# A hand-synchronised five-engine kernel for embedding gather, two-layer CIN with split float32r matmuls, and the top MLP

A Trainium2 kernel in raw Bass, reviewed for correctness before it was run.

## The reference

~~~python
import numpy as np
import jax
import jax.numpy as jnp
def _softmax(x, axis=-1):
    return jax.nn.softmax(x, axis=axis)
def _gelu(x):
    return jax.nn.gelu(x, approximate=True)
def _silu(x):
    return jax.nn.silu(x)
def _sigmoid(x):
    return jax.nn.sigmoid(x)
def _layernorm(x, axis=-1, eps=1e-05):
    m = jnp.mean(x, axis=axis, keepdims=True)
    v = jnp.var(x, axis=axis, keepdims=True)
    return (x - m) / jnp.sqrt(v + eps)
def _scatter_add(tgt, idx, src, axis=0):
    return tgt.at[idx].add(src)
def _segment_sum(src, seg, n):
    return jax.ops.segment_sum(src, seg, n)
kernel_name = 'mk_dlrm_tower_d1_rec_r8_8f3510'
def setup_inputs(seed: int=0):
    np.random.seed(seed)
    _w = jnp.asarray
    def _rec_inputs():
        import jax
        import jax.numpy as jnp
        _tk = jax.random.key(seed)
        dense_ctx = jax.random.normal(jax.random.fold_in(_tk, 190), (1024, 16), jnp.float32)
        ids = jnp.stack([jax.random.randint(jax.random.fold_in(_tk, 200 + f), (1024,), 0, v, jnp.int32) for f, v in enumerate([1000, 125000, 125000, 12500, 12500, 1000, 1000, 1250, 12500, 12500, 12500, 1000, 12500, 1000, 1000, 12500, 125000, 1250, 125000, 1250, 1250, 12500, 1000, 12500, 1000, 1250, 125000, 1000, 125000, 1250, 1250, 1250])], axis=1)
        tbl_0 = 0.05 * jax.random.normal(jax.random.fold_in(_tk, 500 + 0), (1000, 32), jnp.float32)
        tbl_1 = 0.05 * jax.random.normal(jax.random.fold_in(_tk, 500 + 1), (125000, 32), jnp.float32)
        tbl_2 = 0.05 * jax.random.normal(jax.random.fold_in(_tk, 500 + 2), (125000, 32), jnp.float32)
        tbl_3 = 0.05 * jax.random.normal(jax.random.fold_in(_tk, 500 + 3), (12500, 32), jnp.float32)
        tbl_4 = 0.05 * jax.random.normal(jax.random.fold_in(_tk, 500 + 4), (12500, 32), jnp.float32)
        tbl_5 = 0.05 * jax.random.normal(jax.random.fold_in(_tk, 500 + 5), (1000, 32), jnp.float32)
        tbl_6 = 0.05 * jax.random.normal(jax.random.fold_in(_tk, 500 + 6), (1000, 32), jnp.float32)
        tbl_7 = 0.05 * jax.random.normal(jax.random.fold_in(_tk, 500 + 7), (1250, 32), jnp.float32)
        tbl_8 = 0.05 * jax.random.normal(jax.random.fold_in(_tk, 500 + 8), (12500, 32), jnp.float32)
        tbl_9 = 0.05 * jax.random.normal(jax.random.fold_in(_tk, 500 + 9), (12500, 32), jnp.float32)
        tbl_10 = 0.05 * jax.random.normal(jax.random.fold_in(_tk, 500 + 10), (12500, 32), jnp.float32)
        tbl_11 = 0.05 * jax.random.normal(jax.random.fold_in(_tk, 500 + 11), (1000, 32), jnp.float32)
        tbl_12 = 0.05 * jax.random.normal(jax.random.fold_in(_tk, 500 + 12), (12500, 32), jnp.float32)
        tbl_13 = 0.05 * jax.random.normal(jax.random.fold_in(_tk, 500 + 13), (1000, 32), jnp.float32)
        tbl_14 = 0.05 * jax.random.normal(jax.random.fold_in(_tk, 500 + 14), (1000, 32), jnp.float32)
        tbl_15 = 0.05 * jax.random.normal(jax.random.fold_in(_tk, 500 + 15), (12500, 32), jnp.float32)
        tbl_16 = 0.05 * jax.random.normal(jax.random.fold_in(_tk, 500 + 16), (125000, 32), jnp.float32)
        tbl_17 = 0.05 * jax.random.normal(jax.random.fold_in(_tk, 500 + 17), (1250, 32), jnp.float32)
        tbl_18 = 0.05 * jax.random.normal(jax.random.fold_in(_tk, 500 + 18), (125000, 32), jnp.float32)
        tbl_19 = 0.05 * jax.random.normal(jax.random.fold_in(_tk, 500 + 19), (1250, 32), jnp.float32)
        tbl_20 = 0.05 * jax.random.normal(jax.random.fold_in(_tk, 500 + 20), (1250, 32), jnp.float32)
        tbl_21 = 0.05 * jax.random.normal(jax.random.fold_in(_tk, 500 + 21), (12500, 32), jnp.float32)
        tbl_22 = 0.05 * jax.random.normal(jax.random.fold_in(_tk, 500 + 22), (1000, 32), jnp.float32)
        tbl_23 = 0.05 * jax.random.normal(jax.random.fold_in(_tk, 500 + 23), (12500, 32), jnp.float32)
        tbl_24 = 0.05 * jax.random.normal(jax.random.fold_in(_tk, 500 + 24), (1000, 32), jnp.float32)
        tbl_25 = 0.05 * jax.random.normal(jax.random.fold_in(_tk, 500 + 25), (1250, 32), jnp.float32)
        tbl_26 = 0.05 * jax.random.normal(jax.random.fold_in(_tk, 500 + 26), (125000, 32), jnp.float32)
        tbl_27 = 0.05 * jax.random.normal(jax.random.fold_in(_tk, 500 + 27), (1000, 32), jnp.float32)
        tbl_28 = 0.05 * jax.random.normal(jax.random.fold_in(_tk, 500 + 28), (125000, 32), jnp.float32)
        tbl_29 = 0.05 * jax.random.normal(jax.random.fold_in(_tk, 500 + 29), (1250, 32), jnp.float32)
        tbl_30 = 0.05 * jax.random.normal(jax.random.fold_in(_tk, 500 + 30), (1250, 32), jnp.float32)
        tbl_31 = 0.05 * jax.random.normal(jax.random.fold_in(_tk, 500 + 31), (1250, 32), jnp.float32)
        _rk = jax.random.fold_in(_tk, 7)
        W_top1 = 0.0606339 * jax.random.normal(jax.random.fold_in(_tk, 801), (272, 512), jnp.float32)
        W_top2 = 0.0441942 * jax.random.normal(jax.random.fold_in(_tk, 802), (512, 256), jnp.float32)
        W_top3 = 0.0625 * jax.random.normal(jax.random.fold_in(_tk, 803), (256, 1), jnp.float32)
        b_top1 = jnp.zeros((512,), jnp.float32)
        b_top2 = jnp.zeros((256,), jnp.float32)
        return (dense_ctx, ids, tbl_0, tbl_1, tbl_2, tbl_3, tbl_4, tbl_5, tbl_6, tbl_7, tbl_8, tbl_9, tbl_10, tbl_11, tbl_12, tbl_13, tbl_14, tbl_15, tbl_16, tbl_17, tbl_18, tbl_19, tbl_20, tbl_21, tbl_22, tbl_23, tbl_24, tbl_25, tbl_26, tbl_27, tbl_28, tbl_29, tbl_30, tbl_31, W_top1, b_top1, W_top2, b_top2, W_top3)
    dense_ctx, ids, tbl_0, tbl_1, tbl_2, tbl_3, tbl_4, tbl_5, tbl_6, tbl_7, tbl_8, tbl_9, tbl_10, tbl_11, tbl_12, tbl_13, tbl_14, tbl_15, tbl_16, tbl_17, tbl_18, tbl_19, tbl_20, tbl_21, tbl_22, tbl_23, tbl_24, tbl_25, tbl_26, tbl_27, tbl_28, tbl_29, tbl_30, tbl_31, W_top1, b_top1, W_top2, b_top2, W_top3 = _rec_inputs()
    def _L0_rec_setup():
        import jax, jax.numpy as jnp
        import numpy as np
        B, F, D = (512, 32, 32)
        LAYER_SIZE = [128, 128]
        def _cin_forward(inputs, filters):
            x0 = inputs
            prev = inputs
            outs = []
            for W in filters:
                z = jnp.einsum('bhd,bmd->bhmd', x0, prev)
                b, h, m, d = z.shape
                z = z.reshape(b, h * m, d)
                cur = jnp.einsum('bpd,pn->bnd', z, W[0])
                cur = jax.nn.relu(cur)
                prev = cur
                outs.append(cur)
            result = jnp.concatenate(outs, axis=1)
            return jnp.sum(result, axis=-1)
        key = jax.random.key(seed)
        k1, k2, k3 = jax.random.split(key, 3)
        inputs = jax.random.normal(k1, (B, F, D), dtype=jnp.float32)
        field_nums = [F] + LAYER_SIZE
        filter_0 = jax.random.normal(k2, (1, field_nums[0] * field_nums[0], field_nums[1]), dtype=jnp.float32) * 0.05
        filter_1 = jax.random.normal(k3, (1, field_nums[0] * field_nums[1], field_nums[2]), dtype=jnp.float32) * 0.05
        return {'inputs': inputs, 'filter_0': filter_0, 'filter_1': filter_1}
    _L0_rec_all = _L0_rec_setup()
    _L0_rec_in = {k: v for k, v in _L0_rec_all.items() if k in ('filter_0', 'filter_1')}
    del _L0_rec_all
    return {'dense_ctx': dense_ctx, 'ids': ids, 'tbl_0': tbl_0, 'tbl_1': tbl_1, 'tbl_2': tbl_2, 'tbl_3': tbl_3, 'tbl_4': tbl_4, 'tbl_5': tbl_5, 'tbl_6': tbl_6, 'tbl_7': tbl_7, 'tbl_8': tbl_8, 'tbl_9': tbl_9, 'tbl_10': tbl_10, 'tbl_11': tbl_11, 'tbl_12': tbl_12, 'tbl_13': tbl_13, 'tbl_14': tbl_14, 'tbl_15': tbl_15, 'tbl_16': tbl_16, 'tbl_17': tbl_17, 'tbl_18': tbl_18, 'tbl_19': tbl_19, 'tbl_20': tbl_20, 'tbl_21': tbl_21, 'tbl_22': tbl_22, 'tbl_23': tbl_23, 'tbl_24': tbl_24, 'tbl_25': tbl_25, 'tbl_26': tbl_26, 'tbl_27': tbl_27, 'tbl_28': tbl_28, 'tbl_29': tbl_29, 'tbl_30': tbl_30, 'tbl_31': tbl_31, 'W_top1': W_top1, 'b_top1': b_top1, 'W_top2': W_top2, 'b_top2': b_top2, 'W_top3': W_top3, 'L0_rec_filter_0': _L0_rec_in['filter_0'], 'L0_rec_filter_1': _L0_rec_in['filter_1']}
def reference(dense_ctx, ids, tbl_0, tbl_1, tbl_2, tbl_3, tbl_4, tbl_5, tbl_6, tbl_7, tbl_8, tbl_9, tbl_10, tbl_11, tbl_12, tbl_13, tbl_14, tbl_15, tbl_16, tbl_17, tbl_18, tbl_19, tbl_20, tbl_21, tbl_22, tbl_23, tbl_24, tbl_25, tbl_26, tbl_27, tbl_28, tbl_29, tbl_30, tbl_31, W_top1, b_top1, W_top2, b_top2, W_top3, L0_rec_filter_0, L0_rec_filter_1):
    import jax
    import jax.numpy as jnp
    def _L0_rec_ref(inputs, filter_0, filter_1):
        import jax, jax.numpy as jnp
        import numpy as np
        B, F, D = (512, 32, 32)
        LAYER_SIZE = [128, 128]
        def _cin_forward(inputs, filters):
            x0 = inputs
            prev = inputs
            outs = []
            for W in filters:
                z = jnp.einsum('bhd,bmd->bhmd', x0, prev)
                b, h, m, d = z.shape
                z = z.reshape(b, h * m, d)
                cur = jnp.einsum('bpd,pn->bnd', z, W[0])
                cur = jax.nn.relu(cur)
                prev = cur
                outs.append(cur)
            result = jnp.concatenate(outs, axis=1)
            return jnp.sum(result, axis=-1)
        return _cin_forward(inputs, (filter_0, filter_1))
    e = jnp.stack([tbl_0[ids[:, 0]], tbl_1[ids[:, 1]], tbl_2[ids[:, 2]], tbl_3[ids[:, 3]], tbl_4[ids[:, 4]], tbl_5[ids[:, 5]], tbl_6[ids[:, 6]], tbl_7[ids[:, 7]], tbl_8[ids[:, 8]], tbl_9[ids[:, 9]], tbl_10[ids[:, 10]], tbl_11[ids[:, 11]], tbl_12[ids[:, 12]], tbl_13[ids[:, 13]], tbl_14[ids[:, 14]], tbl_15[ids[:, 15]], tbl_16[ids[:, 16]], tbl_17[ids[:, 17]], tbl_18[ids[:, 18]], tbl_19[ids[:, 19]], tbl_20[ids[:, 20]], tbl_21[ids[:, 21]], tbl_22[ids[:, 22]], tbl_23[ids[:, 23]], tbl_24[ids[:, 24]], tbl_25[ids[:, 25]], tbl_26[ids[:, 26]], tbl_27[ids[:, 27]], tbl_28[ids[:, 28]], tbl_29[ids[:, 29]], tbl_30[ids[:, 30]], tbl_31[ids[:, 31]]], axis=1)
    z = _L0_rec_ref(e, L0_rec_filter_0, L0_rec_filter_1)
    z = z.reshape(z.shape[0], -1)
    h = jnp.concatenate([z, dense_ctx], axis=1)
    h = jnp.maximum(h @ W_top1 + b_top1, 0.0)
    h = jnp.maximum(h @ W_top2 + b_top2, 0.0)
    y = h @ W_top3
    return y
_drawn_inputs = setup_inputs
def setup_inputs(seed=0):
    import zlib
    import numpy as np
    out = dict(_drawn_inputs(seed))
    spreads = {'b_top1': (0.0, 0.436), 'b_top2': (0.0, 0.416)}
    factors = {'tbl_0': 5.874,
     'tbl_1': 5.859,
     'tbl_2': 5.757,
     'tbl_3': 6.459,
     'tbl_4': 5.963,
     'tbl_5': 5.876,
     'tbl_6': 5.927,
     'tbl_7': 6.349,
     'tbl_8': 6.111,
     'tbl_9': 6.174,
     'tbl_10': 5.87,
     'tbl_11': 6.1,
     'tbl_12': 6.003,
     'tbl_13': 6.163,
     'tbl_14': 6.194,
     'tbl_15': 6.115,
     'tbl_16': 6.37,
     'tbl_17': 5.883,
     'tbl_18': 6.292,
     'tbl_19': 6.345,
     'tbl_20': 5.719,
     'tbl_21': 5.934,
     'tbl_22': 6.022,
     'tbl_23': 6.109,
     'tbl_24': 5.938,
     'tbl_25': 6.03,
     'tbl_26': 6.076,
     'tbl_27': 6.408,
     'tbl_28': 5.881,
     'tbl_29': 6.151,
     'tbl_30': 6.176,
     'tbl_31': 5.885,
     'L0_rec_filter_1': 8.0}
    for name, (base, spread) in spreads.items():
        noise = np.random.default_rng([zlib.crc32(name.encode()), seed]).standard_normal(out[name].shape)
        drawn = base * np.exp(spread * noise) if base else spread * noise
        out[name] = jnp.asarray(drawn.astype(out[name].dtype))
    for name, factor in factors.items():
        out[name] = (out[name] * factor).astype(out[name].dtype)
    return out
~~~

## The kernel

A first version; none has passed the check yet.

The kernel gathers 32 embedding fields per group of 128 rows and transposes them into 512-column chunks. It runs both CIN layers as float32r matmuls on high and low parts, so that three cheap passes give near-fp32 results. Layer 0 uses the symmetry of the field pairs, with 16 shifts plus one half-weight shift. A software pipeline of 18 steps per chunk spreads the work over PE, ACT, DVE and Pool under explicit semaphores, and an fp32 three-layer tower follows.

~~~python
from contextlib import ExitStack
import numpy as np
import concourse.bass as bass
from concourse import mybir
ALU = mybir.AluOpType
ACT = mybir.ActivationFunctionType
AX = mybir.AxisListType
F32 = mybir.dt.float32
F32R = mybir.dt.float32r
I32 = mybir.dt.int32
P = 128
B, F, D, N = 1024, 32, 32, 128
GROUPS = B // P
CPG = 8
DPC = D // CPG
COLS = DPC * P
CHUNKS = GROUPS * CPG
LAST = CHUNKS - 1
TILES0 = 4
DENSE, H1, H2 = 16, 512, 256
PAIRS = F // 2
HALF = PAIRS // 2
PER = 2 + PAIRS
HEAD = 2 + HALF
STEPS = CHUNKS * PER
AHEAD = 4
DELTA = 2
SPREADS, PRODS, HIS, LOS = 2, 4, 6, 4
DVE_SUBS = (1, 4, 6, 9, 12, 14, 17)
def place(s):
    if s < 2:
        return s
    if s < HEAD:
        return s + PER - HEAD
    k, j = divmod(s - HEAD, PER)
    return j + 2 if k == LAST else j
def decode(s):
    j = place(s)
    k = -1 if s < HEAD else (s - HEAD) // PER
    if j < 2:
        return 0, k + 1, j
    if j < 2 + HALF:
        return 1, k, j - 2 + HALF
    return 1, k + 1, j - 2 - HALF
def on_dve(s):
    return place(s) in DVE_SUBS
DVE_PER = len(DVE_SUBS)
POOL_PER = PER - DVE_PER
DVE_BEFORE = [0]
for _s in range(STEPS):
    DVE_BEFORE.append(DVE_BEFORE[-1] + on_dve(_s))
def dve_before(s):
    return DVE_BEFORE[s]
def pool_before(s):
    return s - DVE_BEFORE[s]
def last_step(chunk):
    return HEAD + PER * chunk + (1 if chunk < LAST else -1) + HALF
def build(nc, tables, ids, w0a, w0b, w1, consts, dense_t, wt1, wt1d, wt2, wt3, bt1, bt2, out):
    with ExitStack() as ctx:
        def sb(name, shape, dt=F32):
            return ctx.enter_context(nc.sbuf_tensor(name, shape, dt))
        def sem(name):
            return ctx.enter_context(nc.semaphore(name))
        spread = ctx.enter_context(nc.psum_tensor("spread", [P, SPREADS, 2, COLS], F32))
        acc1 = ctx.enter_context(nc.psum_tensor("acc1", [P, 2, COLS], F32))
        acc0 = ctx.enter_context(nc.psum_tensor("acc0", [P, COLS], F32))
        misc = ctx.enter_context(nc.psum_tensor("misc", [P, COLS], F32))
        prod = sb("prod", [P, PRODS, 2, COLS])
        hi = sb("hi", [P, HIS, 2, COLS], F32R)
        lo = sb("lo", [P, LOS, 2, COLS], F32R)
        f1h = sb("f1h", [P, F, N], F32R)
        f1l = sb("f1l", [P, F, N], F32R)
        f0h = sb("f0h", [P, TILES0, N], F32R)
        f0l = sb("f0l", [P, TILES0, N], F32R)
        f16 = sb("f16", [P, N], F32R)
        pick = sb("pick", [P, F, P], F32R)
        shift = sb("shift", [P, 6, P], F32R)
        ident = sb("ident", [P, P])
        ids_sb = sb("ids_sb", [P, GROUPS, F], I32)
        ids_now = sb("ids_now", [P, F], I32)
        rows = sb("rows", [P, F, D])
        emb = sb("emb", [P, 2 * CPG, DPC, 2 * F], F32R)
        stage = sb("stage", [P, DPC, 2, 2 * F])
        est = sb("est", [P, 2, COLS], F32R)
        e4 = sb("e4", [P, COLS])
        c0 = sb("c0", [P, 2, COLS])
        p16 = sb("p16", [P, COLS])
        x16 = sb("x16", [P, COLS], F32R)
        zacc = sb("zacc", [P, 2, GROUPS, COLS])
        zsum = sb("zsum", [P, 2, B])
        wt1_sb = sb("wt1_sb", [P, 2, H1])
        wt1d_sb = sb("wt1d_sb", [DENSE, H1])
        wt2_sb = sb("wt2_sb", [P, H1 // P, H2])
        wt3_sb = sb("wt3_sb", [P, H2 // P])
        bt1_sb = sb("bt1_sb", [P, H1 // P])
        bt2_sb = sb("bt2_sb", [P, H2 // P])
        dense_sb = sb("dense_sb", [DENSE, B])
        raw = zacc[:].rearrange("p a g c -> p (a g c)")
        w1_raw = raw[:, 0:F * N].rearrange("p (h n) -> p h n", n=N)
        at = F * N
        w0a_raw = raw[:, at:at + 5 * N].rearrange("p (t n) -> p t n", n=N)
        at += 5 * N
        w0b_raw = raw[:, at:at + 4 * N].rearrange("p (t n) -> p t n", n=N)
        at += 4 * N
        pick_raw = raw[:, at:at + F]
        at += F
        shift_raw = raw[:, at:at + 6 * P].rearrange("p (t n) -> p t n", n=P)
        ring = prod[:].rearrange("p a b c -> p (a b c)")
        h1 = ring[:, 0:4 * 512].rearrange("p (m c) -> p m c", c=512)
        h2 = ring[:, 4 * 512:6 * 512].rearrange("p (m c) -> p m c", c=512)
        y_sb = ring[0:1, 6 * 512:8 * 512]
        ids_in, f1_in, f0_in, const_in, tower_in = (
            sem(x) for x in ("ids_in", "f1_in", "f0_in", "const_in", "tower_in"))
        split_hi, f0_sum, split_lo, consts_ready, cleared = (
            sem(x) for x in ("split_hi", "f0_sum", "split_lo", "consts_ready", "cleared"))
        ids_ready, gathered, emb_hi, emb_ready = (
            sem(x) for x in ("ids_ready", "gathered", "emb_hi", "emb_ready"))
        staged, turned, est_ready, e4_spread, e4_ready = (
            sem(x) for x in ("staged", "turned", "est_ready", "e4_spread", "e4_ready"))
        spread_ready, prod_ready, hi_ready, lo_pool, lo_dve, step_done = (
            sem(x) for x in ("spread_ready", "prod_ready", "hi_ready", "lo_pool", "lo_dve", "step_done"))
        s16_spread, p16_ready, x16_hi, x16_ready, acc0_done, c0_ready = (
            sem(x) for x in ("s16_spread", "p16_ready", "x16_hi", "x16_ready", "acc0_done", "c0_ready"))
        z0_added, z1_added, z_ready = (sem(x) for x in ("z0_added", "z1_added", "z_ready"))
        h1_sum, h1_ready, h2_sum, h2_ready, y_sum, y_ready, stored = (
            sem(x) for x in ("h1_sum", "h1_ready", "h2_sum", "h2_ready", "y_sum", "y_ready", "stored"))
        def two(ap):
            return ap.unsqueeze(1).to_broadcast([P, 2, COLS])
        block = ctx.enter_context(nc.Block())
        @block.sync
        def _(sp):
            sp.dma_start(ids_sb[:], ids.rearrange("(g p) f -> p g f", p=P)).then_inc(ids_in, 16)
            sp.dma_start(raw[:, F * N + 9 * N:F * N + 9 * N + F + 6 * P],
                         consts[:, 0:F + 6 * P]).then_inc(const_in, 16)
            sp.dma_start(ident[:], consts[:, F + 6 * P:]).then_inc(const_in, 16)
            sp.dma_start(w0a_raw, w0a).then_inc(f0_in, 16)
            sp.dma_start(w0b_raw, w0b).then_inc(f0_in, 16)
            sp.dma_start(w1_raw, w1).then_inc(f1_in, 16)
            sp.dma_start(wt1_sb[:], wt1.rearrange("(t p) n -> p t n", p=P)).then_inc(tower_in, 16)
            sp.dma_start(wt1d_sb[:], wt1d).then_inc(tower_in, 16)
            sp.dma_start(wt2_sb[:], wt2.rearrange("(t p) n -> p t n", p=P)).then_inc(tower_in, 16)
            sp.dma_start(wt3_sb[:], wt3).then_inc(tower_in, 16)
            sp.dma_start(bt1_sb[:], bt1).then_inc(tower_in, 16)
            sp.dma_start(bt2_sb[:], bt2).then_inc(tower_in, 16)
            sp.dma_start(dense_sb[:], dense_t).then_inc(tower_in, 16)
            sp.wait_ge(y_ready, 2)
            sp.dma_start(out.unsqueeze(0), y_sb).then_inc(stored, 16)
            sp.wait_ge(stored, 16)
        @block.gpsimd
        def _(pool):
            def load_ids(g):
                nc.gpsimd.tensor_copy(ids_now[:], ids_sb[:, g, :] if isinstance(g, int)
                                      else ids_sb[:, bass.ds(g, 1), :].rearrange("p a f -> p (a f)")
                                      ).then_inc(ids_ready, 1)
                pool.wait_ge(ids_ready, g + 1)
            def gather(f):
                nc.gpsimd.indirect_dma_start(
                    rows[:, f, :], None, tables[f],
                    bass.IndirectOffsetOnAxis(ap=ids_now[:, f:f + 1], axis=0)).then_inc(gathered, 16)
            def split_rows(g, parity, first=False):
                pool.wait_ge(gathered, (g + 1) * (16 * F))
                if not first:
                    pool.wait_ge(staged, (g - 1) * CPG)
                src = rows[:].rearrange("p f d -> p d f")
                if isinstance(parity, int):
                    half = emb[:, CPG * parity:CPG * (parity + 1), :, :]
                else:
                    half = emb[:, bass.ds(parity * CPG, CPG), :, :]
                half = half.rearrange("p c d x -> p (c d) x")
                nc.gpsimd.tensor_copy(half[:, :, 0:F], src).then_inc(emb_hi, 1)
                pool.wait_ge(emb_hi, g + 1)
                nc.gpsimd.tensor_tensor(half[:, :, F:2 * F], src, half[:, :, 0:F].bitcast(F32),
                                        ALU.subtract).then_inc(emb_ready, 1)
                pool.wait_ge(emb_ready, g + 1)
            def sub(s, base=None, per=0):
                def n(rate, const):
                    return const if base is None else base * (rate * per) + const
                pool.wait_ge(hi_ready, n(PER, s + 1))
                if s >= LOS:
                    pool.wait_ge(step_done, n(PER, s + 1 - LOS))
                nc.gpsimd.tensor_tensor(lo[:, s % LOS], prod[:, s % PRODS],
                                        hi[:, s % HIS].bitcast(F32), ALU.subtract).then_inc(lo_pool, 1)
            def iteration(k, fields, base=None, per=0):
                js = range(HALF if k == LAST else PER)
                mine = [s for s in (HEAD + k * PER + j for j in js) if not on_dve(s)]
                for i, s in enumerate(mine):
                    sub(s, base, per)
                    for f in fields[len(fields) * i // len(mine):len(fields) * (i + 1) // len(mine)]:
                        gather(f)
            pool.wait_ge(ids_in, 16)
            load_ids(0)
            for f in range(F):
                gather(f)
            split_rows(0, 0, first=True)
            load_ids(1)
            for s in range(HEAD):
                if not on_dve(s):
                    sub(s)
            for k in range(6):
                iteration(k, range(6 * k, min(6 * k + 6, F)))
            split_rows(1, 1, first=True)
            with pool.Fori(0, GROUPS - 2) as i:
                load_ids(i + 2)
                for m in range(CPG):
                    fields = range(5 * m, min(5 * m + 5, F))
                    iteration(6 + m, fields, i, CPG)
                split_rows(i + 2, i % 2)
            for k in range(6 + CPG * (GROUPS - 2), CHUNKS):
                iteration(k, range(0))
        @block.scalar
        def _(act):
            def stage_chunk(c, ring_at, group):
                act.wait_ge(emb_ready, group + 1)
                if not (isinstance(c, int) and c == 0):
                    act.wait_ge(turned, c)
                src = emb[:].bitcast(F32).rearrange("p a d x -> p (a d x)")
                size = DPC * 2 * F
                src = (src[:, bass.ds(ring_at * size, size)] if not isinstance(ring_at, int)
                       else src[:, ring_at * size:(ring_at + 1) * size])
                src = src.rearrange("p (d x) -> p d x", d=DPC)
                nc.scalar.activation(stage[:], src.unsqueeze(2).to_broadcast([P, DPC, 2, 2 * F]),
                                     ACT.Copy).then_inc(staged, 1)
            def store_est(c, parity):
                act.wait_ge(turned, c + 1)
                nc.scalar.activation(est[:, parity], misc[:], ACT.Copy).then_inc(est_ready, 1)
            def store_e4(c):
                act.wait_ge(e4_spread, c + 1)
                nc.scalar.activation(e4[:], misc[:], ACT.Copy).then_inc(e4_ready, 1)
            def round_16(c):
                act.wait_ge(p16_ready, c + 1)
                if not (isinstance(c, int) and c == 0):
                    act.wait_ge(acc0_done, c)
                nc.scalar.activation(x16[:], p16[:], ACT.Copy).then_inc(x16_hi, 1)
            def relu_c0(c, parity, used=None):
                act.wait_ge(acc0_done, c + 1)
                if used is not None:
                    act.wait_ge(prod_ready, used)
                nc.scalar.activation(c0[:, parity], acc0[:], ACT.Relu).then_inc(c0_ready, 1)
            def round_step(s, n):
                act.wait_ge(prod_ready, n(PER, s + 1))
                if s >= HIS:
                    act.wait_ge(step_done, n(PER, s + 1 - HIS))
                nc.scalar.activation(hi[:, s % HIS], prod[:, s % PRODS], ACT.Copy).then_inc(hi_ready, 1)
            def iteration(k, base=None):
                def n(rate, const):
                    return const if base is None else base * (rate * 2) + const
                for j in range(HALF if k == LAST else PER):
                    s = HEAD + k * PER + j
                    round_step(s, n)
                    j = place(s)
                    if j == 2 and k < LAST:
                        round_16(n(1, k + 1))
                    if j == 5 and k + 2 < CHUNKS:
                        c = n(1, k + 2)
                        stage_chunk(c, c % (2 * CPG), c // CPG)
                    if j == 6 and k < LAST:
                        relu_c0(n(1, k + 1), (k + 1) % 2, n(PER, last_step(k - 1) + 1))
                    if j == 9 and k + 2 < CHUNKS:
                        store_est(n(1, k + 2), k % 2)
                    if j == 12 and k + 2 < CHUNKS:
                        store_e4(n(1, k + 2))
            def static(rate, const):
                return const
            act.wait_ge(const_in, 32)
            nc.scalar.activation(shift[:], shift_raw, ACT.Copy).then_inc(consts_ready, 1)
            nc.scalar.activation(pick[:], pick_raw.unsqueeze(2).to_broadcast([P, F, P]),
                                 ACT.Copy).then_inc(consts_ready, 1)
            act.wait_ge(f0_in, 32)
            nc.scalar.activation(f16[:], w0a_raw[:, 4, :], ACT.Copy).then_inc(split_hi, 1)
            act.wait_ge(f0_sum, 1)
            nc.scalar.activation(f0h[:], w0a_raw[:, 0:4, :], ACT.Copy).then_inc(split_hi, 1)
            act.wait_ge(f1_in, 16)
            nc.scalar.activation(f1h[:], w1_raw, ACT.Copy).then_inc(split_hi, 1)
            stage_chunk(0, 0, 0)
            store_est(0, 0)
            store_e4(0)
            stage_chunk(1, 1, 0)
            round_step(0, static)
            round_step(1, static)
            round_16(0)
            relu_c0(0, 0)
            for s in range(2, HEAD):
                round_step(s, static)
                if s == 3:
                    store_est(1, 1)
                if s == 5:
                    store_e4(1)
            with act.Fori(0, (CHUNKS - 2) // 2) as i:
                iteration(0, i)
                iteration(1, i)
            iteration(LAST - 1)
            iteration(LAST)
            act.wait_ge(tower_in, 16 * 7)
            for half in range(2):
                for m in range(H1 // P):
                    act.wait_ge(h1_sum, 4 * half + m + 1)
                    if half:
                        act.wait_ge(h2_sum, 2)
                    nc.scalar.activation(h1[:, m], spread[:, m // 2, m % 2], ACT.Relu,
                                         bias=bt1_sb[:, m:m + 1]).then_inc(h1_ready, 1)
                for m in range(H2 // P):
                    act.wait_ge(h2_sum, 2 * half + m + 1)
                    if half:
                        act.wait_ge(y_sum, 1)
                    nc.scalar.activation(h2[:, m], acc1[:, m], ACT.Relu,
                                         bias=bt2_sb[:, m:m + 1]).then_inc(h2_ready, 1)
                act.wait_ge(y_sum, half + 1)
                nc.scalar.activation(y_sb[:, 512 * half:512 * (half + 1)], acc0[0:1, :],
                                     ACT.Copy).then_inc(y_ready, 1)
        @block.vector
        def _(dve):
            def product(s, n):
                layer, c, item = decode(s)
                dve.wait_ge(spread_ready, n(PER, s + 1))
                if s >= PRODS:
                    old = s - PRODS
                    if on_dve(old):
                        dve.wait_ge(lo_dve, n(DVE_PER, dve_before(old) + 1))
                    else:
                        dve.wait_ge(lo_pool, n(POOL_PER, pool_before(old) + 1))
                if layer == 0:
                    if item == 0:
                        dve.wait_ge(e4_ready, n(1, c + 1))
                    other = e4[:]
                else:
                    if item == 0:
                        dve.wait_ge(c0_ready, n(1, c + 1))
                    other = c0[:, c % 2]
                nc.vector.tensor_tensor(prod[:, s % PRODS], spread[:, s % SPREADS], two(other),
                                        ALU.mult).then_inc(prod_ready, 1)
            def sub(s, n):
                dve.wait_ge(hi_ready, n(PER, s + 1))
                if s >= LOS:
                    dve.wait_ge(step_done, n(PER, s + 1 - LOS))
                nc.vector.tensor_tensor(lo[:, s % LOS], prod[:, s % PRODS],
                                        hi[:, s % HIS].bitcast(F32), ALU.subtract).then_inc(lo_dve, 1)
            def product_16(c):
                dve.wait_ge(s16_spread, c + 1)
                if not (isinstance(c, int) and c == 0):
                    dve.wait_ge(x16_ready, c)
                nc.vector.tensor_tensor(p16[:], misc[:], e4[:], ALU.mult).then_inc(p16_ready, 1)
            def lo_16(c):
                dve.wait_ge(x16_hi, c + 1)
                nc.vector.tensor_tensor(x16[F:2 * F], p16[F:2 * F], x16[F:2 * F].bitcast(F32),
                                        ALU.subtract).then_inc(x16_ready, 1)
            def zslice(layer, g):
                if isinstance(g, int):
                    return zacc[:, layer, g, :]
                return zacc[:, layer, bass.ds(g, 1), :].rearrange("p a c -> p (a c)")
            def add_z0(c, parity, g):
                dve.wait_ge(z0_added, c + 1)
                z = zslice(0, g)
                nc.vector.tensor_tensor(z, c0[:, parity], z, ALU.add).then_inc(z0_added, 1)
            def add_z1(c, parity, g, done):
                dve.wait_ge(step_done, done)
                dve.wait_ge(z1_added, c + 1)
                z = zslice(1, g)
                nc.vector.scalar_tensor_tensor(out=z, in0=acc1[:, parity], scalar=0.0, in1=z,
                                               op0=ALU.max, op1=ALU.add).then_inc(z1_added, 1)
            def iteration(k, base=None):
                def n(rate, const):
                    return const if base is None else base * (rate * 2) + const
                c = n(1, k)
                for j in range(HALF if k == LAST else PER):
                    s = HEAD + k * PER + j
                    product(s, n)
                    if on_dve(s - DELTA):
                        sub(s - DELTA, n)
                    j = place(s)
                    if j == 2 and k < LAST:
                        product_16(n(1, k + 1))
                    if j == 4 and k < LAST:
                        lo_16(n(1, k + 1))
                    if j == 7:
                        add_z0(c, k % 2, c // CPG)
                    if j == 15:
                        add_z1(c, k % 2, c // CPG, n(PER, last_step(k) + 1))
            def static(rate, const):
                return const
            dve.wait_ge(f0_in, 32)
            nc.vector.tensor_tensor(w0a_raw[:, 0:4, :], w0a_raw[:, 0:4, :], w0b_raw,
                                    ALU.add).then_inc(f0_sum, 1)
            dve.wait_ge(split_hi, 1)
            nc.vector.tensor_tensor(f16[2 * F:3 * F], w0a_raw[2 * F:3 * F, 4, :],
                                    f16[2 * F:3 * F].bitcast(F32), ALU.subtract).then_inc(split_lo, 1)
            nc.vector.memset(f16[3 * F:4 * F].bitcast(F32), 0.0).then_inc(split_lo, 1)
            dve.wait_ge(split_hi, 2)
            nc.vector.tensor_tensor(f0l[:], w0a_raw[:, 0:4, :], f0h[:].bitcast(F32),
                                    ALU.subtract).then_inc(split_lo, 1)
            dve.wait_ge(split_hi, 3)
            nc.vector.tensor_tensor(f1l[:], w1_raw, f1h[:].bitcast(F32),
                                    ALU.subtract).then_inc(split_lo, 1)
            dve.wait_ge(consts_ready, 2)
            dve.wait_ge(split_lo, 4)
            nc.vector.memset(zacc[:, 0], 0.0).then_inc(z0_added, 1)
            nc.vector.memset(zacc[:, 1], 0.0).then_inc(z1_added, 1)
            product(0, static)
            product(1, static)
            product_16(0)
            if on_dve(0):
                sub(0, static)
            if on_dve(1):
                sub(1, static)
            lo_16(0)
            for s in range(2, HEAD):
                product(s, static)
                if s - DELTA >= 2 and on_dve(s - DELTA):
                    sub(s - DELTA, static)
            with dve.Fori(0, (CHUNKS - 2) // 2) as i:
                iteration(0, i)
                iteration(1, i)
            iteration(LAST - 1)
            iteration(LAST)
            for s in range(STEPS - DELTA, STEPS):
                if on_dve(s):
                    sub(s, static)
            add_z1(LAST, LAST % 2, GROUPS - 1, STEPS)
            dve.wait_ge(z0_added, CHUNKS + 1)
            dve.wait_ge(z1_added, CHUNKS + 1)
            for half in range(2):
                for layer in range(2):
                    gs = slice(half * GROUPS // 2, (half + 1) * GROUPS // 2)
                    nc.vector.tensor_reduce(
                        zsum[:, layer, 512 * half:512 * (half + 1)].rearrange("p (g b) -> p g b", b=P),
                        zacc[:, layer, gs, :].rearrange("p g (d b) -> p g b d", b=P),
                        AX.X, ALU.add).then_inc(z_ready, 1)
        @block.tensor
        def _(pe):
            def spread_step(s, n):
                layer, c, item = decode(s)
                if s >= SPREADS:
                    pe.wait_ge(prod_ready, n(PER, s + 1 - SPREADS))
                if layer == 0 and item == 0:
                    pe.wait_ge(est_ready, n(1, c + 1))
                for i in range(2):
                    lhs = shift[:, 2 * item + i] if layer == 0 else pick[:, 2 * item + i]
                    mm = pe.matmul(spread[:, s % SPREADS, i], lhs, est[:, c % 2], start=True, stop=True)
                mm.then_inc(spread_ready, 1)
                if layer == 0 and item == 1:
                    pe.wait_ge(e4_ready, n(1, c + 1))
                    pe.matmul(misc[:], shift[:, 4], est[:, c % 2], start=True,
                              stop=True).then_inc(s16_spread, 1)
            def products(s, n):
                layer, c, item = decode(s)
                if on_dve(s):
                    pe.wait_ge(lo_dve, n(DVE_PER, dve_before(s) + 1))
                else:
                    pe.wait_ge(lo_pool, n(POOL_PER, pool_before(s) + 1))
                if layer == 0 and item == 0 and not (s < HEAD):
                    pe.wait_ge(c0_ready, n(1, c))
                if layer == 1 and item == 0 and not (s < HEAD):
                    pe.wait_ge(z1_added, n(1, c))
                wh, wl = (f0h, f0l) if layer == 0 else (f1h, f1l)
                acc = acc0[:] if layer == 0 else acc1[:, c % 2]
                for i in range(2):
                    w = 2 * item + i
                    h, l = hi[:, s % HIS, i], lo[:, s % LOS, i]
                    pe.matmul(acc, wl[:, w], h, start=(w == 0), stop=False)
                    pe.matmul(acc, wh[:, w], l, start=False, stop=False)
                    mm = pe.matmul(acc, wh[:, w], h, start=False,
                                   stop=(layer == 1 and w == F - 1))
                mm.then_inc(step_done, 1)
            def products_16(c):
                pe.wait_ge(x16_ready, c + 1)
                pe.matmul(acc0[:], f16[:], x16[:], start=False, stop=True).then_inc(acc0_done, 1)
            def turn(c):
                pe.wait_ge(staged, c + 1)
                if not (isinstance(c, int) and c == 0):
                    pe.wait_ge(p16_ready, c)
                for d in range(DPC):
                    src = stage[:, d].rearrange("p r x -> p (r x)")
                    t = pe.transpose(misc[:, d * P:(d + 1) * P], src, ident[:])
                t.then_inc(turned, 1)
            def spread_e4(c, parity):
                pe.wait_ge(est_ready, c + 1)
                pe.matmul(misc[:], shift[:, 5], est[:, parity], start=True,
                          stop=True).then_inc(e4_spread, 1)
            def iteration(k, base=None):
                def n(rate, const):
                    return const if base is None else base * (rate * 2) + const
                for j in range(HALF if k == LAST else PER):
                    s = HEAD + k * PER + j
                    if s + AHEAD < STEPS:
                        spread_step(s + AHEAD, n)
                    products(s, n)
                    j = place(s)
                    if j == 2 and k < LAST:
                        products_16(n(1, k + 1))
                    if j == 5 and k + 2 < CHUNKS:
                        turn(n(1, k + 2))
                    if j == 8 and k + 2 < CHUNKS:
                        spread_e4(n(1, k + 2), k % 2)
            def static(rate, const):
                return const
            pe.wait_ge(const_in, 32)
            pe.wait_ge(consts_ready, 2)
            turn(0)
            spread_e4(0, 0)
            spread_step(0, static)
            spread_step(1, static)
            pe.wait_ge(split_hi, 3)
            pe.wait_ge(split_lo, 4)
            products(0, static)
            products(1, static)
            products_16(0)
            for s in range(2, 2 + AHEAD):
                spread_step(s, static)
            for s in range(2, HEAD):
                if s == 3:
                    turn(1)
                if s == 5:
                    spread_e4(1, 1)
                spread_step(s + AHEAD, static)
                products(s, static)
            with pe.Fori(0, (CHUNKS - 2) // 2) as i:
                iteration(0, i)
                iteration(1, i)
            iteration(LAST - 1)
            iteration(LAST)
            pe.wait_ge(tower_in, 16 * 7)
            for half in range(2):
                cols = slice(512 * half, 512 * (half + 1))
                pe.wait_ge(z_ready, 2 * half + 2)
                for m in range(H1 // P):
                    ms = slice(m * P, (m + 1) * P)
                    if half:
                        pe.wait_ge(h1_ready, m + 1)
                    o = spread[:, m // 2, m % 2]
                    pe.matmul(o, wt1_sb[:, 0, ms], zsum[:, 0, cols], start=True, stop=False)
                    pe.matmul(o, wt1_sb[:, 1, ms], zsum[:, 1, cols], start=False, stop=False)
                    pe.matmul(o, wt1d_sb[:, ms], dense_sb[:, cols], start=False,
                              stop=True).then_inc(h1_sum, 1)
                for m in range(H2 // P):
                    if half:
                        pe.wait_ge(h2_ready, m + 1)
                    for t in range(H1 // P):
                        if m == 0:
                            pe.wait_ge(h1_ready, 4 * half + t + 1)
                        mm = pe.matmul(acc1[:, m], wt2_sb[:, t, m * P:(m + 1) * P], h1[:, t],
                                       start=(t == 0), stop=(t == H1 // P - 1))
                    mm.then_inc(h2_sum, 1)
                if half:
                    pe.wait_ge(y_ready, 1)
                for t in range(H2 // P):
                    pe.wait_ge(h2_ready, 2 * half + t + 1)
                    mm = pe.matmul(acc0[0:1, :], wt3_sb[:, t:t + 1], h2[:, t],
                                   start=(t == 0), stop=(t == H2 // P - 1))
                mm.then_inc(y_sum, 1)
def layout_constants():
    k = np.arange(P)
    out = np.zeros((P, F + 7 * P), np.float32)
    half = k < 2 * F
    out[:, :F] = (k[:, None] % F == np.arange(F)[None, :]) & half[:, None]
    col = np.arange(P)
    for t in range(6):
        s = 4 * t + col // F if t < 4 else np.full(P, 16 if t == 4 else 0)
        src = (col % F + s) % F
        out[:, F + t * P:F + (t + 1) * P] = (k[:, None] % F == src[None, :]) & half[:, None]
    out[:, F + 6 * P:] = np.eye(P)
    return out
def kernel(**inputs):
    import concourse.bacc as bacc
    from concourse.bass_utils import run_bass_kernel_spmd
    x = {k: np.asarray(v) for k, v in inputs.items()}
    f0 = x["L0_rec_filter_0"][0].reshape(F, F, N)
    f = np.arange(F)
    w0a = np.zeros((P, 5, N), np.float32)
    w0b = np.zeros((P, 4, N), np.float32)
    for s in range(16):
        r = slice((s % 4) * F, (s % 4 + 1) * F)
        w0a[r, s // 4] = f0[f, (f + s) % F]
        if s:
            w0b[r, s // 4] = f0[(f + s) % F, f]
    for r in range(4):
        w0a[r * F:(r + 1) * F, 4] = f0[f, (f + 16) % F]
    w1 = np.ascontiguousarray(x["L0_rec_filter_1"][0].reshape(F, N, N).transpose(1, 0, 2))
    arrays = {f"tbl_{i}": x[f"tbl_{i}"] for i in range(F)}
    arrays |= {
        "ids": x["ids"], "w0a": w0a, "w0b": w0b, "w1": w1, "consts": layout_constants(),
        "dense_t": np.ascontiguousarray(x["dense_ctx"].T),
        "wt1": x["W_top1"][:2 * N], "wt1d": x["W_top1"][2 * N:], "wt2": x["W_top2"],
        "wt3": np.ascontiguousarray(x["W_top3"].reshape(H2 // P, P).T),
        "bt1": np.ascontiguousarray(x["b_top1"].reshape(H1 // P, P).T),
        "bt2": np.ascontiguousarray(x["b_top2"].reshape(H2 // P, P).T),
    }
    arrays = {f"in_{k}": np.ascontiguousarray(v) for k, v in arrays.items()}
    nc = bacc.Bacc("TRN2", target_bir_lowering=False, num_devices=1)
    ap = {k: nc.dram_tensor(k, v.shape, mybir.dt.from_np(v.dtype), kind="ExternalInput").ap()
          for k, v in arrays.items()}
    out = nc.dram_tensor("out", (B,), F32, kind="ExternalOutput").ap()
    build(nc, [ap[f"in_tbl_{i}"] for i in range(F)], ap["in_ids"], ap["in_w0a"], ap["in_w0b"],
          ap["in_w1"], ap["in_consts"], ap["in_dense_t"], ap["in_wt1"], ap["in_wt1d"], ap["in_wt2"],
          ap["in_wt3"], ap["in_bt1"], ap["in_bt2"], out)
    r = run_bass_kernel_spmd(nc, [arrays], core_ids=[0])
    return r.results[0]["out"].reshape(B, 1)
~~~

## The check

The check is the build for the chip, then a run in the instruction-level simulator with its race detector on. The run must end, and the outputs must be finite and agree with the reference within bounds. The ways it can end:

A. it passes
B. a data race: two accesses to the same memory (SBUF, PSUM or DRAM) that nothing orders, a PSUM bank conflict among them
C. a semaphore race: a wait that different increments can meet, or an increment or clear that is not ordered with a wait and can change what the wait sees
D. deadlock or hang: instructions wait on each other for ever, whether the build finds the cycle, the simulator stops, or the run times out
E. NaN or inf turns up in an output or on the way
F. wrong values: finite, but they differ from the reference by more than the check allows
G. a read of memory that was never written or still holds another tile's data, or an access out of bounds
H. the build refuses the kernel: no space, an operand or instruction that the hardware rules do not allow, or a check of the builder such as low-precision accumulation
I. the chip stops the program with an error

## The review, before the run

**Step order.** `decode` gives steps 0–1 (layer 0, chunk 0) and 2–9 (layer 1, chunk 0, items 0–7). Each iteration k then runs chunk k+1 layer 0, chunk k items 8–15, and chunk k+1 items 0–7. The last iteration has 8 steps, so 10 + 63·18 + 8 = 1152 = `STEPS`. A two-iteration trip is 36 steps, divisible by 2, 4 and 6. Pool's eight-iteration trip is 144 steps, divisible by 4 and 6. All static slot indices therefore hold. Places 10–17 in the head continue the cycle, so 7 DVE and 11 Pool subtractions per iteration hold for `old` in the head too.

**prod, hi, lo, spread.**
- `product(s)` waits for lo(s-4), which itself waited for hi(s-4).
- `round_step` waits for products(s-6), which waited for lo(s-6).
- `sub` waits for products(s-4).
- `spread_step` waits for product(s-2).

At PE step s, `spread_step(s+4)` needs product(s+2). Among these rings, that needs only spread(s+2), issued two steps earlier, and lo(s-2). There is no cycle.

**misc bank.** The order is turn(c), `store_est`, `spread_e4`, `store_e4`, the s=16 matmul, `product_16`, turn(c+1). Each link has a wait: `turned`, `est_ready`, `e4_spread`, `e4_ready`, `s16_spread`, `p16_ready`. In iteration k, turn(k+2) is at j=5 and `spread_e4` at j=8. The s=16 matmul goes out at j=15 through AHEAD. The same chain protects `e4`.

**est.** `est[c%2]` is last read for chunk c-2 by the spread of place 9. PE issues that at j=5, just before `turn(c)`, and `store_est` waits for `turned`. This is tight but ordered.

**acc0, acc1, c0.**
- Chunk c restarts acc0 after `c0_ready` ≥ c.
- It restarts its acc1 bank after `z1_added` ≥ c: one memset plus chunks 0 to c-2.
- `relu_c0` for chunk k+1 waits for `last_step(k - 1) + 1` products, or 36i+2 for even k. `add_z0(k-1)` precedes that product on in-order DVE.

**Gathers.** Each group adds 32·16 = 512 to `gathered`. All are awaited before the next group's ids or rows change. `split_rows(g)` waits for `staged` ≥ 8(g-1), which frees the half group g-2 used. Group g is split before iteration 8g-2, where chunk 8g is staged.

**Aliases.** `raw` ends at column 6048 of 8192. The zacc memset follows `consts_ready` 2 and `split_lo` 4, which covers every ACT and DVE reader. h1, h2 and y reuse `prod` only after `z_ready`, which follows all 1152 steps.

**Tower.** Seven loads match 112. The second half waits for the first half's reads of each bank and of h1 and h2. Final z counts are 65 = `CHUNKS + 1`.

**Values.** Shift s uses tile s//4 and block s%4 in both the weights and `shift`. For s=16 all 32 f cover both orders of each pair. The f16 blocks give Wh·xh + Wh·xl + Wl·xh + 0. The dropped low×low term is negligible. Every operand row is written before it is read.

**Space and rules.** SBUF is about 203 KiB per partition, under the roughly 208 KiB the Trainium skill's SBUF page calls usable. PSUM is exactly 8 banks. Each DVE instruction has at most one PSUM input, and Pool touches none.

**Least trust.** `nc.vector.memset(f16[3 * F:4 * F].bitcast(F32), 0.0)` is the only writer of a float32r matmul operand that does not write as float32r. A builder that demands a rounding producer could refuse it, although zero is exact. Next come the register expressions `c % (2 * CPG)` and `c // CPG`, and the reliance on in-order DVE completion to release c0. No ordering hole was found.

Chances: A 62, B 7, C 3, D 4, E 1, F 5, G 3, H 13, I 2.
Forecast: A

## The result

The version passed the check.

## Why

The pass says the build accepted every instruction, the run ended, the race detector found nothing and the values agreed. No earlier try or reduced variant is shown, so what follows rests on reading. Every slip named below was not run.

**The lo ring has no spare step.** PE issues the spread of step s after `products` of s-5 and before `products` of s-4. The chain spread, product, hi therefore implies only that step s-5 is consumed. `lo` has four slots, so the sub needs step s-4 done, and `step_done, n(PER, s + 1 - LOS)` supplies exactly that. One less in that constant would let Pool or DVE overwrite a slot PE may still be reading. `hi` has six slots, so the same chain already covers its reuse.

**The prod ring is as tight.** `product` waits for the sub of s-4, through `lo_pool` with `pool_before(old) + 1` or the matching `lo_dve` count. Without the `+ 1` on the Pool count, DVE could overwrite `prod` while Pool subtracts from it. The rates match: each full iteration of 18 steps has 7 DVE and 11 Pool subs. The loop trips of 36 and 144 steps are whole multiples of the ring lengths they index.

**Blocking waits inside an iteration.** At j=2 PE waits in `products_16` for `x16_ready`. DVE raises it in `lo_16` at j=4, after `product` of place 4. PE issued that spread at j=0, since `AHEAD` is 4. With a lookahead of one, the spread of place 4 would stand after the wait in PE's code. PE would wait for DVE and DVE for PE. At j=8 PE waits for `est_ready`, which ACT raises after rounding place 9. That spread went out at j=5.

**est and misc.** `est[c%2]` is last read by the spread of place 9, issued at j=5 just before `turn`. `store_est` also follows ACT's rounding of place 9, so the buffer is covered twice. In `misc`, `spread_e4` waits for `est_ready`, hence for ACT's read of the transposes. Without it, the matmul could overwrite them and read `est` too early.

**Gathers.** All 32 share `gathered`, and `(g + 1) * (16 * F)` asks for every increment so far. The Trainium skill's "DMA: Bandwidth & Descriptors" page says only the full count shows that data has landed. A smaller count could be met while one row was still in flight.

**The end.** The last `add_z1` waits for `STEPS`. Here no later product implies that PE has finished, so this wait alone protects the final `acc1` bank.

**Values.** `hi` and `lo` keep each product in two parts, and of the four cross products the three matmuls per tile leave out low times low. For s=16 the 32 fields already cover both orders, so `w0b` rightly has no such tile.

**Not settled.** The evidence does not show the size of the error margin. It also does not show which of the redundant waits the race detector relied on.

## On a chip

No chip run is shown, and no skill page gives the float32r rounding or matmul accuracy on which the high/low split depends, so the chip's error is open. Releasing `c0` after `add_z0` also leans on DVE finishing its work in order: ACT waits for `prod_ready`, never for `z0_added`. The Trainium skill's "PSUM — Partial Sum Buffer" page calls the VectorE queue strict FIFO, which supports that order, but it was not run on a chip.

## The review in hindsight

The forecast was right. What decided it was counting the rings against the step numbering: 10 + 63·18 + 8 = 1152, trips of 36 and 144 steps, and a 7/11 split of subs per full iteration whose places the last eight head steps already follow.

One real gap is the deadlock argument. "There is no cycle" was shown for the four rings only. Places where PE blocks inside an iteration, among them `products_16` at j=2, `turn` at j=5 and `spread_e4` at j=8, were not traced against the steps DVE or ACT must first reach. They do close: the spread of place 4 is issued at j=0, that of place 5, which ACT rounds before it stages the chunk for `turn`, at j=1, and that of place 9 at j=5.

The review also did not separate waits that carry the order from waits already implied. It called `est` "tight", although ACT's rounding of place 9 covers it a second time. The `lo` ring, which has no spare step, got one plain line.

The doubts about the float32r `memset` and the register `%` and `//` were reasonable, and the build accepted both.

## What to carry to other kernels

In a hand-synchronised pipeline, work out for each ring how far the lookahead alone orders its reuse, then check that the explicit wait supplies the missing steps; a ring with no spare step deserves the exact count. Trace each blocking wait inside an iteration to the step its producer must reach, and confirm that the work it needs was issued before the wait. Where many DMAs share a semaphore, wait for the sum of the increments of every DMA issued on it so far, and check that no further one is issued on it before that wait unless its issuer has first waited for all of those, since a partial count, or one filled by a later DMA, does not say which data has landed.
